# Start-up DMA placement across the SP and ACT queues, and scatter timing in the first spline convolution's Pool loop

A Trainium2 kernel in raw Bass, reviewed for correctness before it was run.

## The reference

~~~python
import numpy as np
import jax
import jax.numpy as jnp
def _softmax(x, axis=-1):
    return jax.nn.softmax(x, axis=axis)
def _gelu(x):
    return jax.nn.gelu(x, approximate=True)
def _silu(x):
    return jax.nn.silu(x)
def _sigmoid(x):
    return jax.nn.sigmoid(x)
def _layernorm(x, axis=-1, eps=1e-05):
    m = jnp.mean(x, axis=axis, keepdims=True)
    v = jnp.var(x, axis=axis, keepdims=True)
    return (x - m) / jnp.sqrt(v + eps)
def _scatter_add(tgt, idx, src, axis=0):
    return tgt.at[idx].add(src)
def _segment_sum(src, seg, n):
    return jax.ops.segment_sum(src, seg, n)
kernel_name = 'mk_gnn_preln_d2_gnn_r64_03459a'
def setup_inputs(seed: int=0):
    np.random.seed(seed)
    _w = jnp.asarray
    def _rec_inputs():
        import jax
        import jax.numpy as jnp
        _gk = jax.random.key(seed)
        x = -0.0005121 + 1.001 * jax.random.normal(jax.random.fold_in(_gk, 1), (50000, 64), jnp.float32)
        src = jax.random.randint(jax.random.fold_in(_gk, 2), (25000,), 0, 50000, jnp.int32)
        dst = jax.random.randint(jax.random.fold_in(_gk, 3), (25000,), 0, 50000, jnp.int32)
        _o = jnp.argsort(dst, stable=True)
        src = src[_o]
        dst = dst[_o]
        edge_attr_2 = jax.random.uniform(jax.random.fold_in(_gk, 12), (25000, 2), jnp.float32, 0.0, 1)
        edge_attr_3 = 0.00117183 + 1.0004 * jax.random.normal(jax.random.fold_in(_gk, 13), (25000, 3), jnp.float32)
        return (x, src, dst, edge_attr_2, edge_attr_3)
    x, src, dst, edge_attr_2, edge_attr_3 = _rec_inputs()
    def _L0_gnn_setup():
        import jax, jax.numpy as jnp
        import numpy as np
        K = 5
        def spline_conv(x, edge_index, pseudo, W, root, bias):
            N = x.shape[0]
            src, dst = (edge_index[0], edge_index[1])
            xk = jnp.einsum('ni,kio->nko', x, W)
            v = pseudo * (K - 1)
            bot = jnp.floor(v)
            frac = v - bot
            bot = bot.astype(jnp.int32)
            msg = jnp.zeros((src.shape[0], W.shape[2]), dtype=x.dtype)
            for s0 in (0, 1):
                for s1 in (0, 1):
                    b0 = frac[:, 0] if s0 else 1.0 - frac[:, 0]
                    b1 = frac[:, 1] if s1 else 1.0 - frac[:, 1]
                    basis = b0 * b1
                    idx = jnp.clip(bot[:, 0] + s0, 0, K - 1) + K * jnp.clip(bot[:, 1] + s1, 0, K - 1)
                    msg = msg + basis[:, None] * xk[src, idx]
            agg = jax.ops.segment_max(msg, dst, num_segments=N)
            agg = jnp.where(jnp.isfinite(agg), agg, jnp.zeros_like(agg))
            return agg + x @ root + bias
        key = jax.random.key(seed)
        ks = jax.random.split(key, 8)
        N, E, C = (50000, 25000, 64)
        Cin = C
        s = 1.0 / np.sqrt(25 * Cin)
        return {'x': jax.random.normal(ks[0], (N, C), dtype=jnp.float32), 'edge_index': jax.random.randint(ks[1], (2, E), 0, N, dtype=jnp.int32), 'edge_attr': jax.random.uniform(ks[2], (E, 2), dtype=jnp.float32), 'W1': jax.random.normal(ks[3], (25, C, C), dtype=jnp.float32) * s, 'root1': jax.random.normal(ks[4], (C, C), dtype=jnp.float32) / np.sqrt(C), 'bias1': jnp.zeros((C,), dtype=jnp.float32), 'W2': jax.random.normal(ks[5], (25, C, C), dtype=jnp.float32) * s, 'root2': jax.random.normal(ks[6], (C, C), dtype=jnp.float32) / np.sqrt(C), 'bias2': jnp.zeros((C,), dtype=jnp.float32)}
    _L0_gnn_all = _L0_gnn_setup()
    _L0_gnn_in = {k: v for k, v in _L0_gnn_all.items() if k in ('W1', 'root1', 'bias1', 'W2', 'root2', 'bias2')}
    del _L0_gnn_all
    def _L1_gnn_setup():
        import jax, jax.numpy as jnp
        import numpy as np
        M = 50000
        E = 12500
        C_IN = 64
        C_OUT = 64
        DIM = 3
        RADIUS = 1.0
        EPS = 1e-05
        def layer_norm(x, g, b):
            mu = jnp.mean(x, axis=-1, keepdims=True)
            var = jnp.mean((x - mu) ** 2, axis=-1, keepdims=True)
            return (x - mu) * jax.lax.rsqrt(var + EPS) * g + b
        key = jax.random.key(seed)
        ks = jax.random.split(key, 12)
        inv = 1.0 / np.sqrt(C_OUT)
        return {'source': jax.random.randint(ks[0], (E,), 0, M), 'target': jax.random.randint(ks[1], (E,), 0, M), 'features': jax.random.normal(ks[2], (M, C_IN), dtype=jnp.float32), 'hood_coords': jax.random.normal(ks[3], (E, DIM), dtype=jnp.float32), 'Wd1': jax.random.normal(ks[4], (DIM, C_OUT), dtype=jnp.float32) / np.sqrt(DIM), 'bd1': jnp.zeros((C_OUT,), jnp.float32), 'g1': jnp.ones((C_OUT,), jnp.float32), 'b1': jnp.zeros((C_OUT,), jnp.float32), 'Wd2': jax.random.normal(ks[5], (C_OUT, C_OUT), dtype=jnp.float32) * inv, 'bd2': jnp.zeros((C_OUT,), jnp.float32), 'g2': jnp.ones((C_OUT,), jnp.float32), 'b2': jnp.zeros((C_OUT,), jnp.float32), 'W1': jax.random.normal(ks[6], (C_IN, C_OUT), dtype=jnp.float32) / np.sqrt(C_IN), 'W2': jax.random.normal(ks[7], (C_IN, C_OUT), dtype=jnp.float32) / np.sqrt(C_IN), 'W3': jax.random.normal(ks[8], (C_IN, C_OUT), dtype=jnp.float32) / np.sqrt(C_IN)}
    _L1_gnn_all = _L1_gnn_setup()
    _L1_gnn_in = {k: v for k, v in _L1_gnn_all.items() if k in ('Wd1', 'bd1', 'g1', 'b1', 'Wd2', 'bd2', 'g2', 'b2', 'W1', 'W2', 'W3')}
    del _L1_gnn_all
    return {'x': x, 'src': src, 'dst': dst, 'edge_attr_2': edge_attr_2, 'edge_attr_3': edge_attr_3, 'L0_gnn_W1': _L0_gnn_in['W1'], 'L0_gnn_root1': _L0_gnn_in['root1'], 'L0_gnn_bias1': _L0_gnn_in['bias1'], 'L0_gnn_W2': _L0_gnn_in['W2'], 'L0_gnn_root2': _L0_gnn_in['root2'], 'L0_gnn_bias2': _L0_gnn_in['bias2'], 'L1_gnn_Wd1': _L1_gnn_in['Wd1'], 'L1_gnn_bd1': _L1_gnn_in['bd1'], 'L1_gnn_g1': _L1_gnn_in['g1'], 'L1_gnn_b1': _L1_gnn_in['b1'], 'L1_gnn_Wd2': _L1_gnn_in['Wd2'], 'L1_gnn_bd2': _L1_gnn_in['bd2'], 'L1_gnn_g2': _L1_gnn_in['g2'], 'L1_gnn_b2': _L1_gnn_in['b2'], 'L1_gnn_W1': _L1_gnn_in['W1'], 'L1_gnn_W2': _L1_gnn_in['W2'], 'L1_gnn_W3': _L1_gnn_in['W3']}
def reference(x, src, dst, edge_attr_2, edge_attr_3, L0_gnn_W1, L0_gnn_root1, L0_gnn_bias1, L0_gnn_W2, L0_gnn_root2, L0_gnn_bias2, L1_gnn_Wd1, L1_gnn_bd1, L1_gnn_g1, L1_gnn_b1, L1_gnn_Wd2, L1_gnn_bd2, L1_gnn_g2, L1_gnn_b2, L1_gnn_W1, L1_gnn_W2, L1_gnn_W3):
    import jax
    import jax.numpy as jnp
    def _L0_gnn_ref(x, edge_index, edge_attr, W1, root1, bias1, W2, root2, bias2):
        import jax, jax.numpy as jnp
        import numpy as np
        K = 5
        def spline_conv(x, edge_index, pseudo, W, root, bias):
            N = x.shape[0]
            src, dst = (edge_index[0], edge_index[1])
            xk = jnp.einsum('ni,kio->nko', x, W)
            v = pseudo * (K - 1)
            bot = jnp.floor(v)
            frac = v - bot
            bot = bot.astype(jnp.int32)
            msg = jnp.zeros((src.shape[0], W.shape[2]), dtype=x.dtype)
            for s0 in (0, 1):
                for s1 in (0, 1):
                    b0 = frac[:, 0] if s0 else 1.0 - frac[:, 0]
                    b1 = frac[:, 1] if s1 else 1.0 - frac[:, 1]
                    basis = b0 * b1
                    idx = jnp.clip(bot[:, 0] + s0, 0, K - 1) + K * jnp.clip(bot[:, 1] + s1, 0, K - 1)
                    msg = msg + basis[:, None] * xk[src, idx]
            agg = jax.ops.segment_max(msg, dst, num_segments=N)
            agg = jnp.where(jnp.isfinite(agg), agg, jnp.zeros_like(agg))
            return agg + x @ root + bias
        h = jax.nn.relu(spline_conv(x, edge_index, edge_attr, W1, root1, bias1))
        out = spline_conv(h, edge_index, edge_attr, W2, root2, bias2)
        return out
    def _L1_gnn_ref(source, target, features, hood_coords, Wd1, bd1, g1, b1, Wd2, bd2, g2, b2, W1, W2, W3):
        import jax, jax.numpy as jnp
        import numpy as np
        M = 50000
        E = 12500
        C_IN = 64
        C_OUT = 64
        DIM = 3
        RADIUS = 1.0
        EPS = 1e-05
        def layer_norm(x, g, b):
            mu = jnp.mean(x, axis=-1, keepdims=True)
            var = jnp.mean((x - mu) ** 2, axis=-1, keepdims=True)
            return (x - mu) * jax.lax.rsqrt(var + EPS) * g + b
        m = features.shape[0]
        x = hood_coords / RADIUS
        d = jax.nn.gelu(layer_norm(x @ Wd1 + bd1, g1, b1), approximate=False)
        d = jax.nn.gelu(layer_norm(d @ Wd2 + bd2, g2, b2), approximate=False)
        w1 = features @ W1
        w2 = features @ W2
        w3 = features @ W3
        logits = w1[target] - w2[source] + d
        seg_max = jax.ops.segment_max(logits, target, num_segments=m)
        seg_max = jnp.where(jnp.isfinite(seg_max), seg_max, 0.0)
        e = jnp.exp(logits - seg_max[target])
        denom = jax.ops.segment_sum(e, target, num_segments=m)
        a = e / denom[target]
        out = jax.ops.segment_sum(a * (w3[source] + d), target, num_segments=m)
        return out
    edge_index = jnp.stack([src, dst])
    h = jnp.maximum(_layernorm(x, axis=-1), 0.0)
    x = x + _L0_gnn_ref(h, edge_index, edge_attr_2, L0_gnn_W1, L0_gnn_root1, L0_gnn_bias1, L0_gnn_W2, L0_gnn_root2, L0_gnn_bias2)
    h = jnp.maximum(_layernorm(x, axis=-1), 0.0)
    x = x + _L1_gnn_ref(src, dst, h, edge_attr_3, L1_gnn_Wd1, L1_gnn_bd1, L1_gnn_g1, L1_gnn_b1, L1_gnn_Wd2, L1_gnn_bd2, L1_gnn_g2, L1_gnn_b2, L1_gnn_W1, L1_gnn_W2, L1_gnn_W3)
    return x
_drawn_inputs = setup_inputs
def setup_inputs(seed=0):
    import zlib
    import numpy as np
    out = dict(_drawn_inputs(seed))
    spreads = {'L0_gnn_bias1': (0.0, 0.1),
     'L0_gnn_bias2': (0.0, 0.1),
     'L1_gnn_bd1': (0.0, 0.1),
     'L1_gnn_g1': (1.0, 0.2),
     'L1_gnn_b1': (0.0, 0.1),
     'L1_gnn_bd2': (0.0, 0.1),
     'L1_gnn_g2': (1.0, 0.2),
     'L1_gnn_b2': (0.0, 0.1)}
    factors = {}
    for name, (base, spread) in spreads.items():
        noise = np.random.default_rng([zlib.crc32(name.encode()), seed]).standard_normal(out[name].shape)
        drawn = base * np.exp(spread * noise) if base else spread * noise
        out[name] = jnp.asarray(drawn.astype(out[name].dtype))
    for name, factor in factors.items():
        out[name] = (out[name] * factor).astype(out[name].dtype)
    return out
~~~

## The kernel before

This version passed the check below.

Parts that the change does not touch are left out, as marked.

~~~python
from contextlib import ExitStack
import concourse.bass as bass
from concourse import mybir
F32 = mybir.dt.float32
BF16 = mybir.dt.bfloat16
I32 = mybir.dt.int32
ALU = mybir.AluOpType
ACT = mybir.ActivationFunctionType
AX = mybir.AxisListType.X
P = 128
C = 64
K = 5
TPG = 4
EG = TPG * P
NPP = 8
NG = P * NPP
KC = 3
KO = K * C
KR = 2 * K - 1
ARENA = 15200
U = 68
ROW = 3 * U
SLOTS = 4
RESTART = -(2.0 ** 127)
SKIP = 1000000.0
EPS = 1e-5
UNROLL = 4
# ... lines 28 to 67 left out
def build(nc, a, out):
    E = a["src"].shape[0]
    N = a["x"].shape[0]
    EGROUPS = -(-E // EG)
    NGROUPS = -(-N // NG)
    assert EGROUPS == NGROUPS and EGROUPS % 2 == 1
    G = EGROUPS
    TILES = G * TPG
    MT = 2 * TPG
    MG = -(-TILES // MT)
    LAYER2 = ((0, MG - 6), (MG - 6, MG))
    TAILP = (N - (NGROUPS - 1) * NG) // NPP
# ... lines 80 to 82 left out
    REST = E % P
    with ExitStack() as ctx:
        def sb(name, shape, dt=F32):
            return ctx.enter_context(nc.sbuf_tensor(name, shape, dt))
        def sem(name):
            return ctx.enter_context(nc.semaphore(name))
# ... lines 89 to 94 left out
        T1 = nc.dram_tensor("T1", (3 * N, U), F32, kind="Internal").ap()
        M2 = nc.dram_tensor("M2", (TILES * P + 1, C), F32, kind="Internal").ap()
        MT2 = nc.dram_tensor("MT2", (C, TILES * P), F32, kind="Internal").ap()
        B2 = nc.dram_tensor("B2", (TILES * P, 2 * C), F32, kind="Internal").ap()
        begins_d = nc.dram_tensor("begins_d", (TILES * P + 2,), BF16, kind="Internal").ap()
        ends_d = nc.dram_tensor("ends_d", (TILES * P,), BF16, kind="Internal").ap()
        T1n = T1.rearrange("(n three) u -> n (three u)", three=3)
        ident = sb("ident", [P, P])
        zero = sb("zero", [P, U])
        pad16 = sb("pad16", [P, 2], BF16)
        Wk = [sb(f"Wk{i}", [P, KC, K, C]) for i in (1, 2)]
        root = [sb(f"rootpair{i}", [P, P]) for i in (1, 2)]
        bias = [sb(f"bias{i}r", [P, C]) for i in (1, 2)]
        Wd2 = sb("Wd2blocks", [P, 2, C])
        bd2 = sb("bd2r", [P, 4, C])
        mcol = {n: sb(f"{n}c", [P, 1]) for n in ("g1", "b1", "g2", "b2")}
        wsum = sb("wsum", [P, 2, 4])
        spread = sb("spread", [P, 2, P])
# ... lines 113 to 126 left out
        DT = sb("DT", [P, MG * MT // 2, P])
# ... lines 128 to 184 left out
        V = conv_mem.take([P, TPG, K * C])
        ZT = [conv_mem.take([P, K, P]) for _ in (0, 1)]
        Z = [conv_mem.take([P, TPG // 2, K * P]) for _ in (0, 1)]
# ... lines 188 to 193 left out
        BT = P // 4
# ... lines 195 to 216 left out
        XT = [att_mem.take([P, EG]) for _ in (0, 1)]
# ... lines 218 to 228 left out
        ATTR_COLS = len(turns)
# ... lines 230 to 232 left out
        PREP = 10
        COLS = len(turns)
        EVEN1 = FULL1 - FULL1 % 16
        EVENP = P - 16
        ROW_LOADS = 16 * (6 * 4 + 2)
        MLP_WEIGHTS = 16 * (2 + 4 + 2 * len(mcol))
        WEIGHTS = 16 * (2 * (K + 4) + 6)
        bank = [ctx.enter_context(nc.psum_tensor(f"bank{i}", [P, 512], F32)) for i in range(8)]
        output = bank[6][:, :].rearrange("p (t h c) -> p t h c", h=2, c=C)
        s_mem = sem("memsets")
        s_rows = sem("rows_loaded")
        s_w4 = sem("Wd1_rows_loaded")
        s_quad = sem("quadratic_form")
        s_w1 = sem("Wd1_blocks_made")
        s_e3 = sem("attributes_scaled")
        s_mw = sem("mlp_weights_loaded")
        s_w = sem("weights_loaded")
        s_id = sem("ident_built")
# ... lines 251 to 256 left out
        s_rst = sem("restarts_written")
        s_zero, s_m0 = sem("T1_zeroed"), sem("M2_first_row_zeroed")
        s_iota, s_cm = sem("row_numbers_made"), sem("centring_made")
        pool_gate, pe_gate, sp_gate = sem("pool_gate"), sem("pe_gate"), sem("sp_gate")
        block = ctx.enter_context(nc.Block())
        def each(eng, step, before, after, n=G, ahead=2, first=0):
            middle = first + 3
            rounds = max(0, (n - ahead - middle) // UNROLL)
            for g in range(first - before, middle):
                step(Group(None, g))
            if rounds:
                with eng.Fori(0, rounds) as h:
                    for g in range(middle, middle + UNROLL):
                        step(Group(h, g))
            for g in range(middle + UNROLL * rounds, n + after):
                step(Group(None, g))
        def tiles_of(t, g):
            return t[:, bass.ds(g.times(TPG), TPG)]
# ... lines 275 to 307 left out
            "x1": steps("a_x1", "src dst"), "rstd": steps("a_rstd", "ln exp"),
            "bload": pair("a_bload"), "rload": pair("a_rload"), "cut": [sem(f"a_cut_{i}") for i in range(SLOTS)],
            "q": steps("a_q", "q1 q2"),
            "s1": steps("a_s1", "carry max rise"), "exp": steps("a_exp", "fall p gain d0"),
            "s2": steps("a_s2", "pv scan"), "rec": steps("a_rec", "ln exp"), "fin": steps("a_fin", "y out"),
            **signals("a", "gidx sidx xt xr ce sq var xts rt full ft"),
        }
        def scatter_done(eng, s):
            for slot in range(SLOTS):
                eng.wait_ge(s["scattered"][slot], 16 * TPG * ((G + SLOTS - 1 - slot) // SLOTS))
        def stores_done(eng, sems, per=16):
            for par in (0, 1):
                eng.wait_ge(sems[par], per * ((G + 1 - par) // 2))
        @block.sync
        def _(sp):
            def rows_of(q, first, last, src, before=0):
                sp.dma_start(rows_i[first:last, q, 0:P],
                             src[first * P + before:last * P + before].rearrange("(t p) -> t p", p=P)).then_inc(s_rows, 16)
            def rows_of_rest(q, src, before=0):
                at = P * P + before
                sp.dma_start(rows_i[0:EVEN1, q, P:2 * P],
                             src[at:at + EVEN1 * P].rearrange("(t p) -> t p", p=P)).then_inc(s_rows, 16)
                sp.dma_start(rows_i[EVEN1:FULL1, q, P:2 * P],
                             src[at + EVEN1 * P:at + FULL1 * P].rearrange("(t p) -> t p", p=P)).then_inc(s_rows, 16)
                last = REST - max(before, 0)
                sp.dma_start(rows_i[FULL1:FULL1 + 1, q, P:P + last],
                             src[at + FULL1 * P:at + FULL1 * P + last].rearrange("(t p) -> t p", t=1)).then_inc(s_rows, 16)
            sp.wait_ge(s_mem, 3)
            src, dst = a["src"], a["dst"]
            rows_of(0, 0, P, src)
            rows_of(1, 0, P, dst)
            rows_of(3, 0, P, dst, 1)
            sp.dma_start(rows_i[0:1, 2, 1:P], dst[0:P - 1].rearrange("(t p) -> t p", t=1)).then_inc(s_rows, 16)
            rows_of(2, 1, 16, dst, -1)
            rows_of(2, 16, P, dst, -1)
            rows_of_rest(0, src)
            rows_of_rest(1, dst)
            rows_of_rest(2, dst, -1)
            rows_of_rest(3, dst, 1)
            sp.wait_ge(s_prep, PREP)
            for k, d in ((0, begins_d), (1, ends_d)):
                sp.dma_start(d[0:P * P].rearrange("(t p) -> t p", p=P), rows_r[:, k, 0:P]).then_inc(s_rst, 16)
                sp.dma_start(d[P * P:TILES * P].rearrange("(t p) -> t p", p=P),
                             rows_r[0:ROWS1, k, P:2 * P]).then_inc(s_rst, 16)
            sp.dma_start(begins_d[TILES * P:TILES * P + 2].rearrange("(t p) -> t p", t=1), pad16[0:1, :]).then_inc(s_rst, 16)
            sp.dma_start(M2[0:1, :], zero[0:1, 0:C]).then_inc(s_m0, 16)
            def node_rows(view, g):
                if g.h is None and g.off == NGROUPS - 1:
                    return view[(NGROUPS - 1) * NG:N].rearrange("(p j) c -> p j c", j=NPP), TAILP
                return view[bass.ds(g.times(NG), NG)].rearrange("(p j) c -> p j c", j=NPP), P
            def load_ends(s, n):
                wait(sp, s["agg"], n - 2)
                sp.sem_inc(sp_gate, 1)
                sp.dma_start(ends_cut[n.parity][:, :],
                             ends_d[bass.ds(n.from_end(G, EG), EG)].rearrange("(a e) -> a e", a=1).broadcast_to([C, EG]))\
                    .then_inc(s["cut"][n.parity], 16)
            sp.wait_ge(s_rst, 80)
            sp.wait_ge(s_col, COLS)
            sp.wait_ge(s_mem, 9)
            s = cs[1]
            def step1(g):
                if (g + 2).within(G):
                    n = g + 2
                    wait(sp, s["ncen"], n - 2)
                    sp.sem_inc(sp_gate, 1)
                    wait_fill(sp, s["xstore"], n - 2, 16)
                    sp.sem_inc(sp_gate, 1)
                    rows, p = node_rows(a["x"], n)
                    sp.dma_start(nx[n.parity][0:p, :, 0:C], rows).then_inc(s["nload"][n.parity], 16)
                if (g + 1).within(G):
                    load_ends(s, g + 1)
                    n = g + 1
                    wait_fill(sp, s["nload"], n, 16)
                    sp.sem_inc(sp_gate, 1)
                    rows, p = node_rows(T1n, n)
                    sp.dma_start(rows[:, :, 2 * U:ROW], nx[n.parity][0:p]).then_inc(s["xstore"][n.parity], 16)
                if g.within(G):
                    wait(sp, s["out"], g, "out")
                    sp.sem_inc(sp_gate, 1)
                    rows, p = node_rows(T1n, g)
                    sp.dma_start(rows[:, :, U:2 * U], no[g.parity][0:p]).then_inc(s["nstore"][g.parity], 16)
            each(sp, step1, 2, 0, ahead=3)
            t = cs[2]
            scatter_done(sp, s)
            stores_done(sp, s["nstore"])
            stores_done(sp, s["xstore"])
            def step2(g):
# ... lines 395 to 421 left out
                if g.within(G):
                    wait(sp, t["base"], g, "out")
                    sp.sem_inc(sp_gate, 1)
                    sp.dma_start(B2[bass.ds(g.from_end(G, EG), EG)].rearrange("(t p) c -> p t c", p=P),
                                 be[g.parity]).then_inc(t["bstore"][g.parity], 16)
            each(sp, step2, 1, 2)
            for name in ("mstore", "tstore", "bstore"):
                stores_done(sp, t[name])
            def step3(g):
                if (g + 2).within(G):
# ... lines 432 to 437 left out
                    sp.dma_start(begins_cut[n.slot(SLOTS)][:, :],
                                 begins_d[bass.ds(n.times(EG), EG + 2)].rearrange("(a e) -> a e", a=1).broadcast_to([P, EG + 2]))\
                        .then_inc(at["cut"][n.slot(SLOTS)], 16)
                if (g + 1).within(G):
# ... lines 442 to 444 left out
                    sp.dma_start(b2[n.parity], B2[bass.ds(n.times(EG), EG)].rearrange("(t p) c -> p t c", p=P))\
                        .then_inc(at["bload"][n.parity], 16)
            each(sp, step3, 2, 0, ahead=2)
        @block.gpsimd
        def _(pool):
# ... lines 450 to 453 left out
            pool.iota(rowI[:, :], pattern=[[P, TILES]], base=1, channel_multiplier=1).then_inc(s_iota, 1)
            pool.wait_ge(s_mem, 7)
            pool.wait_ge(s_rows, ROW_LOADS)
            for i in (0, 1):
                W = a[f"L0_gnn_W{i + 1}"]
                for k0 in range(K):
                    lo = C * (k0 % 2)
                    pool.dma_start(Wk[i][lo:lo + C, k0 // 2],
                                  W.rearrange("(k1 k0) i o -> k0 i k1 o", k0=K)[k0]).then_inc(s_w, 16)
                pool.dma_start(Wk[i][C:P, KC - 1],
                              W.rearrange("(k1 k0) i o -> k0 i k1 o", k0=K)[K - 1]).then_inc(s_w, 16)
                for q in (0, 1):
                    pool.dma_start(root[i][C * q:C * q + C, C * q:C * q + C], a[f"L0_gnn_root{i + 1}"])\
                        .then_inc(s_w, 16)
                pool.dma_start(bias[i][:, :], a[f"L0_gnn_bias{i + 1}"].rearrange("(a c) -> a c", a=1)
                              .broadcast_to([P, C])).then_inc(s_w, 16)
            for q in (0, 1):
                pool.dma_start(Wqk[0:C, q, :], a["L1_gnn_W1"]).then_inc(s_w, 16)
                pool.dma_start(Wqk[C:P, q, :], a["L1_gnn_W2"]).then_inc(s_w, 16)
                pool.dma_start(Wv[C:P, q, :], a["L1_gnn_W3"]).then_inc(s_w, 16)
            third_bound = pool.to_reg(3 * N - 1)
            out_bound = pool.to_reg(N - 1)
            def gather(slot, table, k, width, done):
                for j in range(TPG):
                    pool.indirect_dma_start(
                        out=gath[slot][:, j, k, 0:width], out_offset=None, in_=table,
                        in_offset=bass.IndirectOffsetOnAxis(gidx[slot][:, k * TPG + j:k * TPG + j + 1], 0),
                    ).then_inc(done[slot], 16)
            def scatter(g, s, table, bound, width):
                for j in range(TPG):
                    pool.indirect_dma_start(
                        out=table,
                        out_offset=bass.IndirectOffsetOnAxis(sidx[g.slot(SLOTS)][:, j:j + 1], 0),
                        in_=srow[g.slot(SLOTS)][:, j, 0:width], in_offset=None, bounds_check=bound, oob_is_err=False,
                    ).then_inc(s["scattered"][g.slot(SLOTS)], 16)
            s = cs[1]
            def step(g):
                if (g + 3).within(G):
                    n = g + 3
                    wait(pool, s["gidx"], n)
                    wait(pool, s["ecen"], n - 2)
                    pool.sem_inc(pool_gate, 1)
                    gather(n.parity, a["x"], 0, C, s["gathered"])
                if (g - 1).within(G):
                    n = g - 1
                    if n.h is None and n.off == 0:
                        pool.wait_ge(s_zero, 16)
                    wait(pool, s["sidx"], n)
                    wait(pool, s["rowid"], n)
                    wait(pool, s["row"], n)
                    pool.sem_inc(pool_gate, 1)
                    scatter(n, s, T1, third_bound, U)
            each(pool, step, 3, 1, ahead=3)
            scatter_done(pool, cs[1])
            stores_done(pool, cs[1]["nstore"])
            stores_done(pool, cs[1]["xstore"])
            t = cs[2]
            def step(g):
                n = g + 3
                if n.within(G):
                    wait(pool, t["gidx"], n, "dst")
                    if n.h is None and n.off in (2, 3):
                        pool.wait_ge(m2["first"].sem, MG)
                    wait(pool, t["base"], n - SLOTS, "acc")
                    wait(pool, t["idx"], n - SLOTS)
                    pool.sem_inc(pool_gate, 1)
                    gather(n.slot(SLOTS), T1n, 0, ROW, t["gathered"])
                    gather(n.slot(SLOTS), T1n, 1, ROW, t["gathered"])
            each(pool, step, 3, 0, ahead=3)
            pool.wait_ge(s_m0, 16)
            stores_done(pool, t["mstore"])
            stores_done(pool, t["nstore"])
            def step(g):
                if (g + 3).within(G):
                    n = g + 3
                    wait(pool, at["gidx"], n)
                    wait(pool, at["x1"], n - SLOTS, "src")
                    pool.sem_inc(pool_gate, 1)
                    gather(n.slot(SLOTS), M2, 0, C, at["gathered"])
                if (g - 1).within(G):
                    n = g - 1
                    wait(pool, at["sidx"], n)
                    wait(pool, at["fin"], n, "out")
                    pool.sem_inc(pool_gate, 1)
                    scatter(n, at, out, out_bound, C)
            each(pool, step, 3, 1, ahead=3)
            scatter_done(pool, at)
        @block.scalar
        def _(act):
            act.dma_start(W4[:, 0:3, :], a["L1_gnn_Wd1"].rearrange("(a k) c -> a k c", a=1).broadcast_to([P, 3, C]))\
                .then_inc(s_w4, 16)
            act.dma_start(W4[:, 3, :], a["L1_gnn_bd1"].rearrange("(a c) -> a c", a=1).broadcast_to([P, C]))\
                .then_inc(s_w4, 16)
            act.wait_ge(s_mem, 5)
            for buf, name in ((ea3, "edge_attr_3"), (ea2, "edge_attr_2")):
                v = a[name]
                for first, last in ((0, EVEN1), (EVEN1, FULL1)):
                    at_ = P * P
                    act.dma_start(buf[first:last, 1], v[at_ + first * P:at_ + last * P, :].rearrange("(t p) c -> t (p c)", p=P))\
                        .then_inc(s_rows, 16)
                act.dma_start(buf[:, 0], v[0:P * P, :].rearrange("(t p) c -> t (p c)", p=P)).then_inc(s_rows, 16)
                act.dma_start(buf[FULL1:FULL1 + 1, 1, 0:REST * v.shape[1]],
                              v[E - REST:E, :].rearrange("(t p) c -> t (p c)", t=1)).then_inc(s_rows, 16)
            act.wait_ge(s_mem, 7)
            for q in (0, 1):
                act.dma_start(Wd2[C * q:C * q + C, q, :], a["L1_gnn_Wd2"]).then_inc(s_mw, 16)
                for n, t in mcol.items():
                    act.dma_start(t[C * q:C * q + C, :], a[f"L1_gnn_{n}"].rearrange("(c a) -> c a", a=1))\
                        .then_inc(s_mw, 16)
            for q in range(4):
                act.dma_start(bd2[:, q, :], a["L1_gnn_bd2"].rearrange("(a c) -> a c", a=1).broadcast_to([P, C]))\
                    .then_inc(s_mw, 16)
            def gidx1(g):
                wait_fill(act, cs[1]["gathered"], g - 2, 16 * TPG)
                act.activation(gidx[g.parity][:, 0:TPG], back_tiles_of(srcI, g), ACT.Copy).then_inc(cs[1]["gidx"].sem, 1)
            def gidx2(g):
                wait_fill(act, cs[2]["gathered"], g - SLOTS, 32 * TPG)
                for k, t in ((0, srcI), (1, dstI)):
                    act.activation(gidx[g.slot(SLOTS)][:, k * TPG:(k + 1) * TPG], back_tiles_of(t, g), ACT.Copy)\
                        .then_inc(cs[2]["gidx"].sem, 1)
            def hat_distances():
                for k in range(K):
                    for c, A in ((0, A0), (1, A1)):
                        act.activation(A[:, :, k], vcol[:, c, :], ACT.Abs, scale=float(K - 1),
                                       bias=knots[:, k:k + 1]).then_inc(s_hat, 1)
            def hat_weights():
                act.wait_ge(s_hat, 2 * K)
                for A in (A0, A1):
                    act.activation(A[:, :, 0:K], A[:, :, 0:K], ACT.Relu, scale=-1.0, bias=knots[:, K:K + 1])\
                        .then_inc(s_hat, 1)
                act.wait_ge(s_hat, 2 * K + 2)
                act.activation(A0[:, :, K:KR], A0[:, :, 0:K - 1], ACT.Copy).then_inc(s_hat, 1)
            ZP = 80
            T1z = T1.rearrange("(p r three) u -> three p r u", p=ZP, three=3)
            act.wait_ge(s_rows, ROW_LOADS)
            act.dma_start(T1z[0], zero[0:ZP, :].unsqueeze(1).broadcast_to([ZP, N // ZP, U])).then_inc(s_zero, 16)
            act.wait_ge(s_col, ATTR_COLS)
            hat_distances()
            act.wait_ge(s_mvar, 1)
            act.activation(mst[:, 2, :], mst[:, 1, :], ACT.Sqrt).then_inc(s_mroot, 1)
            for q in (0, 1):
                act.wait_ge(m1["turn"].sem, q + 1)
                full = (4 - 2 * q) * P
                act.activation(e3T[q][:, 0:full], bank[4 + q][:, 0:full], ACT.Copy).then_inc(m1["turned"].sem, 1)
            act.activation(e3T[1][0:4 * MT, full:full + P], bank[5][0:4 * MT, full:full + P], ACT.Copy)\
                .then_inc(m1["turned"].sem, 1)
            act.wait_ge(s_col, COLS)
            for g in (0, 1):
                gidx1(Group(None, g))
            def layer2(first, last):
                def gelu(n):
                    wait(act, m2["first"], Group(None, n))
                    wait(act, m2["product"], Group(None, n - 2))
                    act.activation(mg[n % 2], bank[n % 2][:, :], ACT.Gelu, scale=mcol["g1"][:, :],
                                   bias=mcol["b1"][:, :]).then_inc(m2["gelu"].sem, 1)
                gelu(first)
                for n in range(first, last):
                    if n + 1 < last:
                        gelu(n + 1)
                    if n == 1:
                        hat_weights()
                    wait(act, m2["keep"], Group(None, n))
                    wait(act, m2["var"], Group(None, n - 2))
                    kept = pairs_of_set(DT, n)
                    act.activation(mq[n % 2].rearrange("p (i t) c -> p i (t c)", i=kept.shape[1]), kept, ACT.Square)\
                        .then_inc(m2["square"].sem, 1)
            act.wait_ge(s_mw, MLP_WEIGHTS)
            layer2(*LAYER2[0])
            def conv(n):
                s = cs[n]
                def step(g):
                    def evacuate(g, j):
                        wait(act, s["turn"], g, f"t{j}")
                        first, chunks = (0, 2) if j % 2 == 0 else (2, 3)
                        act.activation(ZT[j // 2][:, first:first + chunks, :], bank[j % 2][:, 0:chunks * P], ACT.Relu)\
# ... lines 629 to 673 left out
                    if (g - 1).within(G):
# ... lines 675 to 678 left out
                        act.activation(srow[e.slot(SLOTS)][:, :, 0:C],
                                       bank[5][:, 0:TPG * C].rearrange("p (t c) -> p t c", c=C), ACT.Copy)\
                            .then_inc(s["row"].sem, 1)
                each(act, step, 3, 1, ahead=3)
            act.wait_ge(s_w, WEIGHTS)
            nc.scalar.mul(Wqk[C:P, :, :], Wqk[C:P, :, :], -1.0).then_inc(s_neg, 1)
# ... lines 685 to 702 left out
            act.activation(mst[:, 2, :], mst[:, 1, :], ACT.Sqrt).then_inc(s_mroot, 1)
            def step(g):
                wait(act, m3["turn"], g)
                act.activation(DT[:, bass.ds(g.times(MT // 2), MT // 2), :],
                               bank[g.parity][:, :].rearrange("p (t e) -> p t e", e=P), ACT.Gelu,
                               scale=mcol["g2"][:, :], bias=mcol["b2"][:, :]).then_inc(m3["gelu"].sem, 1)
            each(act, step, 0, 0, MG)
            act.preload_act_table_set("natural_log_exp_and_others")
            def step(g):
                if (g - 1).within(G):
                    e = g - 1
# ... lines 714 to 745 left out
                if (g + 1).within(G):
# ... lines 747 to 751 left out
                    act.activation(rstd[:, :], rstd[:, :], ACT.Exp, scale=-0.5).then_inc(at["rstd"].sem, 1)
            each(act, step, 3, 1, ahead=3)
        @block.tensor
        def _(pe):
# ... lines 756 to 776 left out
            def layer2(first, last):
# ... lines 778 to 797 left out
                for n in range(first, last):
# ... lines 799 to 802 left out
                    for q in range(MT // 2):
                        mm = pe.matmul(bank[2 + n % 2][:, q * P:q * P + P], mg[n % 2][:, q * P:q * P + P],
                                       Wd2[:, :, :].rearrange("k t c -> k (t c)"), start=True, stop=True)
                    mm.then_inc(m2["product"].sem, 1)
            pe.wait_ge(s_w1, 2)
            pe.wait_ge(s_wc, 6)
            layer2(*LAYER2[0])
            def conv(n):
# ... lines 811 to 880 left out
                def turn_back(e):
# ... lines 882 to 887 left out
                    tr.then_inc(s["at"].sem, 1)
                def step(g):
                    if g.within(G):
                        product_pair(g, 0)
# ... lines 892 to 909 left out
                    if (g - 1).within(G):
                        turn_back(g - 1)
                each(pe, step, 1, 1)
            pe.wait_ge(s_w, WEIGHTS)
            pe.wait_ge(s_neg, 1)
# ... lines 915 to 917 left out
            conv(2)
            each(pe, lambda g: turn_chunk(g, m3, mx3), 0, 0, MG)
            end_of(pe, m3["gelu"], MG)
            def offsets(e, b, reader, name):
                wait(pe, at[reader], e - 2, name)
                pairs = DT[:, bass.ds(e.times(TPG // 2), TPG // 2), :]
                for j in (0, 1):
                    pe.matmul(bank[b + e.parity].rearrange("p (t h e) -> p h t e", h=2, e=P)[:, j],
                              spread[:, j, :], pairs, start=(j == 0), stop=False, skip_group_check=True)
            def step(g):
                if g.within(G):
                    wait(pe, at["xts"], g)
# ... lines 930 to 959 left out
                if g.within(G):
# ... lines 961 to 966 left out
                    tr.then_inc(at["rt"].sem, 1)
            each(pe, step, 2, 0)
        @block.vector
        def _(dve):
            V_ = nc.vector
            V_.memset(pad16[:, :], 0.0)
            for t in srow:
                V_.memset(t[:, :, C:U], 0.0)
            V_.memset(rows_i[:, 0], 0).then_inc(s_mem, 1)
            V_.memset(rows_i[:, 1], int(SKIP)).then_inc(s_mem, 1)
            V_.memset(rows_i[:, 2:4], -1).then_inc(s_mem, 1)
            V_.memset(ea2[:, :, :], 0.0).then_inc(s_mem, 1)
            V_.memset(ea3[:, :, :], 0.0).then_inc(s_mem, 1)
            for t in (root[0][:, :], root[1][:, :], Wd2[:, :, :], Wv[:, :, :], spread[:, :, :]):
                V_.memset(t, 0.0)
            for k in range(K):
                V_.memset(knots[:, k:k + 1], -float(k))
            V_.memset(knots[:, K:K + 1], 1.0)
            V_.memset(E3x[:, :, :], 1.0).then_inc(s_mem, 1)
            V_.memset(zero[:, :], 0.0).then_inc(s_mem, 1)
            n = 0
            def prep(ins):
# ... lines 989 to 991 left out
            def centre_weights(n, w, p, b):
# ... lines 993 to 998 left out
                dve.wait_ge(s_wc, 3 * n + 2)
                V_.tensor_tensor(w[:, :, :], w[:, :, :], mean.unsqueeze(2).broadcast_to([p, b, C]), ALU.add)\
                    .then_inc(s_wc, 1)
            q_ = 0
# ... lines 1003 to 1012 left out
            for i, at_ in ((0, 0), (1, 3), (2, 5)):
                form(V_.tensor_tensor(crossed[:, at_:at_ + 3 - i, :], W4[:, i + 1:4, :],
                                      W4[:, i:i + 1, :].broadcast_to([P, 3 - i, C]), ALU.mult))
            dve.wait_ge(s_quad, q_)
            form(V_.tensor_reduce(own, squared, AX, ALU.add))
# ... lines 1018 to 1027 left out
            dve.wait_ge(s_quad, q_)
            form(V_.tensor_tensor(squared, W4, picked.unsqueeze(2).broadcast_to([P, 4, C]), ALU.mult))
            dve.wait_ge(s_quad, q_)
            form(V_.tensor_reduce(own_row, squared.rearrange("p k c -> p c k"), AX, ALU.add))
            dve.wait_ge(s_rows, ROW_LOADS)
            dve.wait_ge(s_mem, 7)
            prep(V_.tensor_copy(rows_f[:, 0], rows_i[:, 0]))
            prep(V_.tensor_scalar(rows_f[:, 1], rows_i[:, 1], float(N - 1), None, ALU.min))
# ... lines 1036 to 1077 left out
            for i in (0, 1):
                V_.tensor_tensor(Wd1[i], own_row.unsqueeze(1).broadcast_to([P, BT // 2, C]),
                                 in_tile[:, i * (BT // 2):(i + 1) * (BT // 2)].unsqueeze(2).broadcast_to([P, BT // 2, C]),
                                 ALU.mult).then_inc(s_w1, 1)
            dve.wait_ge(s_mroot, 1)
            V_.reciprocal(mst[:, 1, :], mst[:, 2, :]).then_inc(s_e3, 1)
            dve.wait_ge(s_e3, 1)
            V_.tensor_tensor(E3x[:, :, :], E3x[:, :, :], mst[:, 1, :].unsqueeze(2).broadcast_to([P, MG * MT, 4]), ALU.mult)\
                .then_inc(s_e3, 1)
            def chunk_of(t, g):
# ... lines 1088 to 1090 left out
            def roots(s, n):
                V_.tensor_scalar(mst[:, 1, :], mst[:, 0, :], 1.0 / C, EPS, ALU.mult, ALU.add).then_inc(s_mvar, 1)
                dve.wait_ge(s_mroot, n)
                V_.reciprocal(mst[:, 1, :], mst[:, 2, :]).then_inc(s_mem, 1)
                dve.wait_ge(s_mem, 8 + n)
            def norm(g, s, mx):
                wait(dve, s["turn"], g - 2)
                V_.tensor_tensor(as_chunk(mx[g.parity]), chunk_of(mc, g),
                                 mst[:, 1, bass.ds(g.times(MT), MT)].unsqueeze(2).broadcast_to([P, MT, C]),
                                 ALU.mult).then_inc(s["norm"].sem, 1)
            def set_up():
                dve.wait_ge(s_mw, MLP_WEIGHTS)
                centre_weights(1, Wd2, P, 2)
                centre_weights(2, bd2, P, 4)
                dve.wait_ge(s_wc, 9)
                dve.wait_ge(s_id, 2)
# ... lines 1107 to 1114 left out
                for q in (0, 1):
                    half = slice(q * C, q * C + C)
                    V_.tensor_copy(spread[half, q, :].rearrange("p (h c) -> p h c", h=2),
                                   ident[half, half].unsqueeze(1).broadcast_to([C, 2, C]))
                dve.wait_ge(s_rst, 80)
                for i in (0, 1):
                    V_.memset(nx[i][:, :, C:U], 0.0)
                    V_.memset(no[i][:, :, C:U], 0.0)
                V_.memset(agg[1], 0.0).then_inc(s_mem, 1)
                V_.memset(jst[:, :, :], 1.0).then_inc(s_mem, 1)
                dve.wait_ge(s_mem, 9)
            set_up()
            def layer2(first, last):
# ... lines 1128 to 1133 left out
                for n in range(first, last):
# ... lines 1135 to 1137 left out
                    V_.tensor_tensor(kept, bank[2 + n % 2].rearrange("p (i e) -> p i e", e=width),
                                     bd2.rearrange("p t c -> p (t c)")[:, 0:width].unsqueeze(1).broadcast_to([P, runs_, width]),
                                     ALU.add).then_inc(m2["keep"].sem, 1)
                    if n > first:
# ... lines 1142 to 1144 left out
            def conv(n):
                s = cs[n]
                jsum, jmean, jv, jy, jt = (jst[:, k, :] for k in range(5))
                def scaled(g):
                    wait(dve, s["norm"], g, "rstd")
                    wait(dve, s["z"], g - 1, "z3")
                    V_.tensor_tensor(a0r[:, :, :], back_tiles_of(A0, g),
                                     jy[:, 0:TPG].unsqueeze(2).broadcast_to([P, TPG, KR]), ALU.mult)\
                        .then_inc(s["a0r"].sem, 1)
                def sum_ends(g):
# ... lines 1155 to 1160 left out
                def spread_z(g, j):
# ... lines 1162 to 1175 left out
                    V_.tensor_tensor(Z[g.parity][:, j // 2, at_:at_ + KO].rearrange("p (k c) -> p k c", c=C),
                                     row.broadcast_to([P, K, C]),
                                     w.unsqueeze(2).broadcast_to([P, K, C]), ALU.mult).then_inc(s["z"].sem, 1)
                def scan(g):
                    wait(dve, s["mt"], g)
# ... lines 1181 to 1188 left out
                def weigh(g, j):
                    wait(dve, s["prod"], g, f"m{j}")
                    wait(dve, s["comb"], g - 1, "msg")
                    V_.tensor_tensor(V[:, j].rearrange("p (k o) -> p k o", o=C),
                                     bank[2 + j % 2][:, 0:KO].rearrange("p (k o) -> p k o", o=C),
                                     A1[:, bass.ds(g.from_end(G, TPG, j), 1), :].rearrange("p t k -> p (t k)")
                                     .unsqueeze(2).broadcast_to([P, K, C]), ALU.mult).then_inc(s["comb"].sem, 1)
                def add_pairs(g):
                    wait(dve, s["comb"], g, "v3")
# ... lines 1198 to 1208 left out
                def node_in(g):
                    if n == 1:
                        wait(dve, s["norm"], g + 1, "rstd")
                        wait(dve, s["npe"], g - 1, "nt")
                        V_.tensor_tensor(nh[:, :, :], nln[:, :, :],
                                         jy[:, TPG:].unsqueeze(2).broadcast_to([P, NPP, C]), ALU.mult)\
                            .then_inc(s["xn"].sem, 1)
                    else:
# ... lines 1217 to 1220 left out
                def node_out(g):
# ... lines 1222 to 1225 left out
                    if n == 2:
                        V_.tensor_tensor(o, r, nt[g.parity][:, :, 2 * U:2 * U + C], ALU.add).then_inc(s["out"].sem, 1)
                        wait(dve, s["out"], g, "acc")
                        r = o
                    V_.tensor_tensor(o, r, bias[n - 1][:, :].unsqueeze(1).broadcast_to([P, NPP, C]), ALU.add)\
                        .then_inc(s["out"].sem, 1)
                def base_out(g):
# ... lines 1233 to 1278 left out
                def plus_eps(g):
# ... lines 1280 to 1283 left out
                    V_.tensor_scalar(jv, jsum, 1.0 / C, EPS, ALU.mult, ALU.add).then_inc(s["norm"].sem, 1)
                def step(g):
                    now, ahead = g.within(G), (g + 1).within(G)
                    e = g + 2
# ... lines 1288 to 1345 left out
            each(dve, lambda g: norm(g, m3, mx3), 0, 0, MG)
            V_.memset(held[1][:, EG:EG + 1], RESTART).then_inc(s_mem, 1)
            V_.memset(full[1][:, EG - 1:EG], 0.0).then_inc(s_mem, 1)
            V_.memset(sums[1][:, EG - 1:EG], 0.0).then_inc(s_mem, 1)
            dve.wait_ge(s_mem, 13)
            s1, s2, fin = at["s1"], at["s2"], at["fin"]
            def hold_full(g):
# ... lines 1353 to 1358 left out
            def x1_ends(g):
                wait_fill(dve, at["gathered"], g, 16 * TPG)
                wait_fill(dve, at["bload"], g, 16)
                X = x1[g.slot(SLOTS)].rearrange("p (t e) c -> p t e c", e=2)
# ... lines 1363 to 1397 left out
            def finish(g):
# ... lines 1399 to 1403 left out
                V_.tensor_tensor(srow[g.slot(SLOTS)][:, :, 0:C], r[:, :, :],
                                 x1[g.slot(SLOTS)].rearrange("p (t e) c -> p t e c", e=2)[:, :, 0, :], ALU.add)\
                    .then_inc(fin.sem, 1)
            def step(g):
                now = g.within(G)
                if now:
# ... lines 1410 to 1423 left out
_INS = ["x", "src", "dst", "edge_attr_2", "edge_attr_3", "L0_gnn_W1", "L0_gnn_root1", "L0_gnn_bias1", "L0_gnn_W2",
        "L0_gnn_root2", "L0_gnn_bias2", "L1_gnn_Wd1", "L1_gnn_bd1", "L1_gnn_g1", "L1_gnn_b1", "L1_gnn_Wd2",
        "L1_gnn_bd2", "L1_gnn_g2", "L1_gnn_b2", "L1_gnn_W1", "L1_gnn_W2", "L1_gnn_W3"]
def kernel(**inputs):
# ... lines 1428 to 1433 left out
    for name in _INS:
        v = _np.ascontiguousarray(inputs[name])
        arrays[f"in_{name}_dram"] = v
        args[name] = nc.dram_tensor(f"in_{name}_dram", v.shape, _mybir.dt.from_np(v.dtype), kind="ExternalInput").ap()
    shape = arrays["in_x_dram"].shape
    out = nc.dram_tensor("out_0_dram", shape, _mybir.dt.float32, kind="ExternalOutput").ap()
# ... lines 1440 to 1443 left out
~~~

## The change

The fourteen small MLP weight loads move from the ACT queue to the SP queue. The large DMA that zeroes the message third of `T1` can then be issued on ACT as soon as the `zero` tile exists, instead of after all the row loads. In the first convolution the Pool engine scatters group g-3 instead of g-1 at step g. Gathers for later groups are then not held up behind a scatter whose rows are still being computed, and the loop's tail is lengthened to match.

~~~diff
--- before.py
+++ after.py
@@ -343,8 +343,17 @@
             rows_of_rest(0, src)
             rows_of_rest(1, dst)
             rows_of_rest(2, dst, -1)
             rows_of_rest(3, dst, 1)
+            sp.wait_ge(s_mem, 7)
+            for q in (0, 1):
+                sp.dma_start(Wd2[C * q:C * q + C, q, :], a["L1_gnn_Wd2"]).then_inc(s_mw, 16)
+                for n, t in mcol.items():
+                    sp.dma_start(t[C * q:C * q + C, :], a[f"L1_gnn_{n}"].rearrange("(c a) -> c a", a=1))\
+                        .then_inc(s_mw, 16)
+            for q in range(4):
+                sp.dma_start(bd2[:, q, :], a["L1_gnn_bd2"].rearrange("(a c) -> a c", a=1).broadcast_to([P, C]))\
+                    .then_inc(s_mw, 16)
             sp.wait_ge(s_prep, PREP)
             for k, d in ((0, begins_d), (1, ends_d)):
                 sp.dma_start(d[0:P * P].rearrange("(t p) -> t p", p=P), rows_r[:, k, 0:P]).then_inc(s_rst, 16)
                 sp.dma_start(d[P * P:TILES * P].rearrange("(t p) -> t p", p=P),
@@ -493,18 +502,18 @@
                     wait(pool, s["gidx"], n)
                     wait(pool, s["ecen"], n - 2)
                     pool.sem_inc(pool_gate, 1)
                     gather(n.parity, a["x"], 0, C, s["gathered"])
-                if (g - 1).within(G):
-                    n = g - 1
+                if (g - 3).within(G):
+                    n = g - 3
                     if n.h is None and n.off == 0:
                         pool.wait_ge(s_zero, 16)
                     wait(pool, s["sidx"], n)
                     wait(pool, s["rowid"], n)
                     wait(pool, s["row"], n)
                     pool.sem_inc(pool_gate, 1)
                     scatter(n, s, T1, third_bound, U)
-            each(pool, step, 3, 1, ahead=3)
+            each(pool, step, 3, 3, ahead=3)
             scatter_done(pool, cs[1])
             stores_done(pool, cs[1]["nstore"])
             stores_done(pool, cs[1]["xstore"])
             t = cs[2]
@@ -553,17 +562,12 @@
                         .then_inc(s_rows, 16)
                 act.dma_start(buf[:, 0], v[0:P * P, :].rearrange("(t p) c -> t (p c)", p=P)).then_inc(s_rows, 16)
                 act.dma_start(buf[FULL1:FULL1 + 1, 1, 0:REST * v.shape[1]],
                               v[E - REST:E, :].rearrange("(t p) c -> t (p c)", t=1)).then_inc(s_rows, 16)
+            ZP = 80
+            T1z = T1.rearrange("(p r three) u -> three p r u", p=ZP, three=3)
             act.wait_ge(s_mem, 7)
-            for q in (0, 1):
-                act.dma_start(Wd2[C * q:C * q + C, q, :], a["L1_gnn_Wd2"]).then_inc(s_mw, 16)
-                for n, t in mcol.items():
-                    act.dma_start(t[C * q:C * q + C, :], a[f"L1_gnn_{n}"].rearrange("(c a) -> c a", a=1))\
-                        .then_inc(s_mw, 16)
-            for q in range(4):
-                act.dma_start(bd2[:, q, :], a["L1_gnn_bd2"].rearrange("(a c) -> a c", a=1).broadcast_to([P, C]))\
-                    .then_inc(s_mw, 16)
+            act.dma_start(T1z[0], zero[0:ZP, :].unsqueeze(1).broadcast_to([ZP, N // ZP, U])).then_inc(s_zero, 16)
             def gidx1(g):
                 wait_fill(act, cs[1]["gathered"], g - 2, 16 * TPG)
                 act.activation(gidx[g.parity][:, 0:TPG], back_tiles_of(srcI, g), ACT.Copy).then_inc(cs[1]["gidx"].sem, 1)
             def gidx2(g):
@@ -582,12 +586,8 @@
                     act.activation(A[:, :, 0:K], A[:, :, 0:K], ACT.Relu, scale=-1.0, bias=knots[:, K:K + 1])\
                         .then_inc(s_hat, 1)
                 act.wait_ge(s_hat, 2 * K + 2)
                 act.activation(A0[:, :, K:KR], A0[:, :, 0:K - 1], ACT.Copy).then_inc(s_hat, 1)
-            ZP = 80
-            T1z = T1.rearrange("(p r three) u -> three p r u", p=ZP, three=3)
-            act.wait_ge(s_rows, ROW_LOADS)
-            act.dma_start(T1z[0], zero[0:ZP, :].unsqueeze(1).broadcast_to([ZP, N // ZP, U])).then_inc(s_zero, 16)
             act.wait_ge(s_col, ATTR_COLS)
             hat_distances()
             act.wait_ge(s_mvar, 1)
             act.activation(mst[:, 2, :], mst[:, 1, :], ACT.Sqrt).then_inc(s_mroot, 1)
~~~

## The check

The check is the build for the chip, then a run in the instruction-level simulator with its race detector on. The run must end, and the outputs must be finite and agree with the reference within bounds. The ways it can end:

A. it passes
B. a data race: two accesses to the same memory (SBUF, PSUM or DRAM) that nothing orders, a PSUM bank conflict among them
C. a semaphore race: a wait that different increments can meet, or an increment or clear that is not ordered with a wait and can change what the wait sees
D. deadlock or hang: instructions wait on each other for ever, whether the build finds the cycle, the simulator stops, or the run times out
E. NaN or inf turns up in an output or on the way
F. wrong values: finite, but they differ from the reference by more than the check allows
G. a read of memory that was never written or still holds another tile's data, or an access out of bounds
H. the build refuses the kernel: no space, an operand or instruction that the hardware rules do not allow, or a check of the builder such as low-precision accumulation
I. the chip stops the program with an error

## The review, before the run

**Order of the `T1` zeroing and the scatters (least trusted).** Two DMAs write the message third of `T1`. The ACT DMA into `T1z[0]` writes rows 3k, columns 0 to U, for all 50000 nodes. It signals only `s_zero`. The Pool scatters then write message rows into the same third.

The only wait on `s_zero` in the visible code is in the Pool step: `if n.h is None and n.off == 0: pool.wait_ge(s_zero, 16)`. It is decided when the step is traced, so what matters is where group 0 is traced.

- `each` runs Python steps for `range(first - before, middle)`, which is -3..2 with `Group(None, g)`. It then traces `range(3, 7)` with `Group(h, g)`.
- G = 49, so rounds = (49 - 3 - 3) // 4 = 10. The loop covers 3..42 and the tail 43..51.
- Before the change, `n = g - 1` reached 0 at g = 1, in the unrolled prologue. There `n.h` is None and the wait was emitted.
- Now `n = g - 3` reaches 0 at g = 3, the first step of the hardware loop. There `n` has `h` set and offset 0, so the condition is false. In the prologue n is -6..-1, which is not within G. In the tail n is 40..48, never 0.

The wait is therefore never emitted. The remaining waits before the scatter are `sidx`, `rowid` and `row`. They concern index and message tiles, and none of them shows that the zeroing DMA has landed. Issuing the zeroing earlier makes it likely to finish first (50000 × 68 × 4 = 13.6 MB) but creates no edge. The Trainium skill's DMA page says nothing orders DMAs across the engines and that the completion semaphore is the ordering an author has.

The later `T1n` accesses in layer 2 lose the edge as well. `scatter_done` on SP and Pool covered the zeroing only through this one wait. A detector that follows semaphores should report a write/write race on `T1`, even if the values come out right.

**MLP weights on SP: safe.** There are 2 + 8 + 4 = 14 DMAs of 16, which is 224 = `MLP_WEIGHTS`. `Wd2` is zeroed by Vector before the sixth and seventh `s_mem` increments, and SP now has `sp.wait_ge(s_mem, 7)`. `mcol` and `bd2` have no earlier writer in the visible code. ACT and Vector still wait for the full count.

**SP start-up deadlock: none.** Vector makes its first seven `s_mem` increments before any wait, and the row loads are issued ahead of the new wait.

**Dropped `act.wait_ge(s_rows, ROW_LOADS)`: safe as far as visible.** The next ACT work waits on `s_col`, downstream of the row loads. `knots` is written before the sixth `s_mem` increment, and `zero` is covered by `s_mem` ≥ 7.

**Scatter counts: safe.** Steps -3..51 with lag 3 scatter groups 0..48 once each, so `scatter_done` sees the same totals. Loop offsets 0..3 keep the slot residues under an unroll of 4.

**Slot reuse and deadlock: probably safe.** `srow` and `sidx` have 4 slots. Scatter n-4 now runs at Pool step n-1, where it was step n-3. ACT writes `srow` for group n at its step n+1, so that chain moves forward. Pool step n-1 first needs `ecen` of group n and `gidx` of n+2, both early stages. The `rowid` and `sidx` producers are not shown. If one ran well ahead and waited for the slot, a cycle could appear.

**Gather buffers, shapes, numerics: unchanged.** Gathers keep their parity slots and the `ecen` wait. No arithmetic, dtype or access pattern changes.

Chances: A 5%, B 85%, C 1%, D 5%, E 1%, F 2%, G 0.5%, H 0.4%, I 0.1%.

Forecast: B.

## The result

The version failed with a data race.

~~~text
RaceCondition: Single-core race (core 0)
WRITE(T1) without proper synchronization with prior op WRITE(T1) that updates T1_zeroed to 16, but this WRITE only waited on T1_zeroed >= 0. Both are SDMA packets (numbered per (queue, engine) ring, over the whole run, in the order their producers registered them): prior is packets on HWDGE queue of Activation (qActDynamicHW) engines 0,1,2,3,4,5,6,7,8,9,10,11,12,13,14,15 (#10 on engine 0); current is packet #52 on SWDGE queue 0 (qPoolDynamic) engine 0: different DMA queues, and nothing but a waited semaphore orders packets across queues. Remedy: wait the earlier DMA's semaphore before issuing  [cut]
Prior Instruction I-1999 : ACT DMACopy wait:S[memsets]>=7 out=[dt.float32@T1_set:[[204, 50000], [1, 1], [1, 68]]] in=[dt.float32@zero_set:[[68, 80], [0, 625], [1, 68]]] queue=qActDynamicHW mode=Copy oob_is_err=True cce_op=AluOpType.bypass single_packet=False ant_dge_precooked=False  update:S[T1_zeroed]+=16
Current Instruction I-1044 :  PL DMACopy out=[dt.float32@T1_set:[[68, 150000], [1, 68]]] in=[dt.float32@srow0_set:[[272, 128], [1, 68]], dt.int32@sidx0_set:[[4, 128], [1, 1]], R[Pool_val_149999_920]] queue=qPoolDynamic mode=Copy oob_is_err=False cce_op=AluOpType.bypass single_packet=False ant_dge_precooked=False  update:S[c1_scattered_0]+=16
~~~

## The repair

A later version passed the same check. Against the failing version:

~~~diff
--- before.py
+++ after.py
@@ -499,20 +499,19 @@
             def step(g):
                 if (g + 3).within(G):
                     n = g + 3
                     wait(pool, s["gidx"], n)
                     wait(pool, s["ecen"], n - 2)
                     pool.sem_inc(pool_gate, 1)
                     gather(n.parity, a["x"], 0, C, s["gathered"])
                 if (g - 3).within(G):
                     n = g - 3
-                    if n.h is None and n.off == 0:
-                        pool.wait_ge(s_zero, 16)
+                    pool.wait_ge(s_zero, 16)
                     wait(pool, s["sidx"], n)
                     wait(pool, s["rowid"], n)
                     wait(pool, s["row"], n)
                     pool.sem_inc(pool_gate, 1)
                     scatter(n, s, T1, third_bound, U)
             each(pool, step, 3, 3, ahead=3)
             scatter_done(pool, cs[1])
             stores_done(pool, cs[1]["nstore"])
             stores_done(pool, cs[1]["xstore"])
~~~

## Why

**The fault.** The scatters into `T1` are ordered after the ACT DMA that zeroes its message third by one line in the first convolution's Pool step: `if n.h is None and n.off == 0:` followed by `pool.wait_ge(s_zero, 16)`. That `if` is decided in Python while the step is traced. It needs group 0 to be traced outside the hardware loop. The change moved group 0 inside it.

**The count.** E = 25000 and `EG` = 512 give G = 49. In `each`, `middle = first + 3` is 3, and `rounds` is (49 - 3 - 3) // 4 = 10.

- The prologue traces g = -3..2 with `Group(None, g)`.
- The loop body traces g = 3..6 with `Group(h, g)`.
- The tail traces g = 43..51, again with `Group(None, g)`.

With `n = g - 1`, group 0 came at g = 1 in the prologue, so the wait was emitted. With `n = g - 3` it comes at g = 3, the first step of the loop body, where `n.h` is not None. In the prologue, n is -6..-1 and lies outside G. In the tail, n is 40..48. No traced step meets both conditions, so Pool never waits on `s_zero`.

**The message.** The tool says the same: the scatter "only waited on T1_zeroed >= 0". The prior write is the ACT DMA, which carries `wait:S[memsets]>=7` and `update:S[T1_zeroed]+=16`. Its output steps 204 elements, 68 long: the first third of every three-row group. The current write is a Pool DMA from `srow0` with offsets from `sidx0` into `T1`. The two are on different queues, and no awaited semaphore links them.

**The repair.** The condition goes and `pool.wait_ge(s_zero, 16)` is traced for every scattered group: four times in the loop body and nine times in the tail. It executes 40 + 9 = 49 times. In the code shown `s_zero` is raised once, by 16, and never cleared, so only the first execution can block. That one stands before group 0's scatter, and Pool runs its stream in order. Every scatter is therefore issued after the zeroing has landed. This is a real ordering, not a silenced check. The other 48 executions are redundant.

**What has no part in it.** The repair keeps the lag of three, the `each(pool, step, 3, 3, ahead=3)` tail, the earlier zeroing DMA and the MLP weight loads on SP, and that version passed. The check found no fault in any of these once the wait exists. In this failure the lag counts because it pushed group 0 across the edge between prologue and loop.

**Not settled.** By the code, the lag alone would have lost the wait with the zeroing DMA in its old place; that combination was not run. Keeping only the test `n.off == 0`, or one wait ahead of `each`, should also suffice; neither was run. The tool names one pair of writes, so whether layer 2's accesses to `T1n` would have been reported too is not shown. Nor is it shown whether the outputs would have been wrong.

## On a chip

It could do harm: the Trainium skill's page "DMA: Bandwidth & Descriptors" states that nothing orders DMAs across the engines and that the completion semaphore is the ordering an author has, so a late zeroing write could wipe a message row that a scatter had already stored. The zeroing is issued at start-up and the first scatter follows several stages of work, so the usual timing may hide it. No chip run and no timing is shown.

## The review in hindsight

The review was right, in cause and in letter. The step that decided it was to write out the three ranges of `each` with numbers and put group 0 in each version: g = 1 in the prologue before, g = 3 in the loop after, "so the condition is false". It also ruled out the prologue and the tail, so no other step could supply the wait.

It did not let the earlier issue of the zeroing DMA stand in for an order: it "makes it likely to finish first" but "creates no edge". The tool's "only waited on T1_zeroed >= 0" is that finding.

The 5% left on deadlock, for the `rowid` and `sidx` producers whose code is left out above, is answered by the repaired version: it keeps the longer lag and passed. The claim that layer 2's `T1n` accesses lose the edge too follows from the code shown, but no run shows it.

## What to carry to other kernels

When a software-pipelined step changes its lag, recount which group falls in the unrolled prologue, the hardware loop and the tail. Then evaluate every trace-time condition such as `n.h is None and n.off == 0` for the new split. A wait guarded by such a condition can vanish without any build error. A once-only semaphore that is never cleared may be waited on at every trip, for its full count and ahead of the access it guards on the engine that issues that access; such a wait does not depend on which range group 0 falls in.
